# A change to a kernel

A Trainium2 kernel in raw Bass. Each change is traced through the code before it is run; then its result is given, and at the end why.

## The inputs

The reference program's inputs, by name, type and shape:

~~~text
x: float32 [32, 64, 256]
cond_256: float32 [32, 64]
mask_SxS_bk1: bool [64, 64]
L0_cond_Wq: float32 [256, 256]
L0_cond_Wk: float32 [256, 256]
L0_cond_Wv: float32 [256, 256]
L0_cond_Wo: float32 [256, 256]
L0_cond_rms_scale: float32 [256]
L0_cond_Wc: float32 [512, 64]
L0_cond_bc: float32 [512]
L0_ffn_router_w: float32 [8, 256]
L0_ffn_w1: float32 [8, 1024, 256]
L0_ffn_b1: float32 [8, 1024]
L0_ffn_w2: float32 [8, 256, 1024]
L0_ffn_b2: float32 [8, 256]
L1_cond_rms_w: float32 [256]
L1_cond_wg_W: float32 [256, 8]
L1_cond_wg_b: float32 [8]
L1_cond_gg_W: float32 [64, 8]
L1_cond_gg_b: float32 [8]
L1_cond_W1: float32 [8, 256, 512]
L1_cond_b1: float32 [8, 512]
L1_cond_W2: float32 [8, 512, 512]
L1_cond_b2: float32 [8, 512]
L1_cond_W3: float32 [8, 512, 256]
L1_cond_b3: float32 [8, 256]
L1_ffn_norm_w: float32 [256]
L1_ffn_wq: float32 [256, 2048]
L1_ffn_keys: float32 [8, 64, 2, 128]
L1_ffn_expert_down: float32 [4096, 256]
L1_ffn_expert_up: float32 [4096, 256]
~~~

## The kernel

This version passes the check below. Parts that the changes do not touch are left out, as marked.

~~~python
from contextlib import ExitStack
import numpy as np
import concourse.bass as bass
from concourse import mybir
F32 = mybir.dt.float32
BF16 = mybir.dt.bfloat16
U32 = mybir.dt.uint32
I32 = mybir.dt.int32
U8 = mybir.dt.uint8
ALU = mybir.AluOpType
ACT = mybir.ActivationFunctionType
AX = mybir.AxisListType
P = 128
BATCH, SEQ, D = 32, 64, 256
TOK = BATCH * SEQ
NT = TOK // P
KD = D // P
# ... lines 18 to 24 left out
PE_N = PKEYS * PKEYS
# ... lines 26 to 30 left out
NC, G2, SUB = PE_N // P, 2 * P, 16
GROUPS = TOK // G2
SPLIT = 4
PART = PE_N // SPLIT
# ... lines 35 to 50 left out
def memory(nc, root):
# ... lines 52 to 54 left out
    m.banks = root.enter_context(nc.psum_tensor("banks", [P, 8, 512], F32))
# ... lines 56 to 81 left out
    m.rows_in = nc.dram_tensor("rows_in", [TOK, D], F32, kind="Internal").ap()
    m.rows_out = nc.dram_tensor("rows_out", [GT * P, D], F32, kind="Internal").ap()
# ... lines 84 to 102 left out
    m.before = sb("before", [P, NT, NE])
# ... lines 104 to 131 left out
    m.wq, m.wk, m.wv, m.wo = (carve(KD, D) for _ in range(4))
    m.xt = [carve(KD, 512) for _ in range(2)]
    m.qt = [carve(KD, 512) for _ in range(2)]
    m.kt = [carve(KD, 512) for _ in range(2)]
    m.kbd = [carve(KD, 8, SEQ) for _ in range(2)]
# ... lines 137 to 140 left out
    m.vbd = [[carve(8, 2 * DH) for _ in range(2)] for _ in range(3)]
# ... lines 142 to 157 left out
    m.hid = carve(NC, G2)
    m.hidf = m.hid.rearrange("p c t -> p (c t)")
# ... lines 160 to 162 left out
    m.downT = carve(KD, PE_N)
    m.up = carve(NC, D)
    m.wkey = carve(KD, 2 * PH * PKEYS)
    m.xnT = carve(KD, TOK)
    m.iotax = carve(P * SUB // 2).bitcast(BF16).rearrange("p (a t) -> p a t", t=SUB)
    attf = m.att[:, :, :].rearrange("p n d -> p (n d)")
    m.lo, m.hi, m.hw = [], [], []
    for n in range(2):
        o = n * 2048
        m.lo.append(attf[:, o:o + 1024].bitcast(BF16).rearrange("p (a t) -> p a t", t=SUB))
        m.hi.append(attf[:, o + 1024:o + 1280].bitcast(BF16).rearrange("p (a t) -> p a t", t=SUB))
        m.hw.append(attf[:, o + 1280:o + 2048].bitcast(BF16).rearrange("p (m a t) -> p m a t", m=3, t=SUB))
    m.sims, m.rest = [m.ht[0][:, :], m.tokens4[:, :]], m.ht[1][:, :]
# ... lines 176 to 193 left out
    m.prod2 = m.rest.bitcast(BF16).rearrange("p (m n) -> p m n", m=16)
# ... lines 195 to 204 left out
ld_wq ld_wkvo ld_xt0 ld_xt1 ld_mask ld_x ld_small ld_w0 ld_w1 ld_rows ld_bias ld_keys ld_down ld_up
# ... lines 206 to 216 left out
sims_done sims_copied sims_taken packs_ready packs_turned w_copied turn_copied rest_taken kept hot_ready g_done weighed_hid
hid_done gelu_done out0_done out1_done out_added ld_store
# ... lines 219 to 286 left out
    banks, ident = m.banks, m.ident
# ... lines 288 to 374 left out
def attention_dve(e, m, s, own):
    banks = m.banks
# ... lines 377 to 398 left out
    def values(i):
        for bb in range(2):
# ... lines 401 to 407 left out
            for par in range(2):
                half = slice(par * SEQ, (par + 1) * SEQ)
                q = e.tensor_copy(m.vbd[i % 3][bb][half, :, par * DH:(par + 1) * DH],
                                  banks[half, vb, 0:P].rearrange("p (h d) -> p h d", h=8))
# ... lines 412 to 472 left out
    banks = m.banks
# ... lines 474 to 531 left out
    banks = m.banks
# ... lines 533 to 563 left out
    banks = m.banks
# ... lines 565 to 609 left out
    banks, score = m.banks, m.logit
# ... lines 611 to 690 left out
    banks = m.banks
# ... lines 692 to 719 left out
def experts0_pe(e, m, s):
    banks = m.banks
# ... lines 722 to 728 left out
    def outputs(j):
        x = expert_of(e, m, j)
        by = B_Y + j % 2
        e.wait_ge(s["h_gelu"], j + 1)
        if j > 1:
            e.wait_ge(s["ys_ready"], j - 1)
        for c in range(F0 // P):
            q = e.matmul(banks[:, by, 0:D], m.ht[j % 2][:, c * P:(c + 1) * P], m.weights[:, bass.ds(x * REG + 2048 + c * D, D)],
                         start=(c == 0), stop=(c == F0 // P - 1))
        q.then_inc(s["y_done"], 1)
# ... lines 739 to 741 left out
    for j in range(GT):
# ... lines 743 to 747 left out
        for half in range(2):
            for c in range(4 * half, 4 * half + 4):
                for k in range(KD):
                    q = e.matmul(banks[:, B_H + 2 * (j % 2) + half, (c % 4) * P:(c % 4 + 1) * P], w[:, k, c * P:(c + 1) * P],
# ... lines 752 to 757 left out
        else:
            outputs(j - 1)
    outputs(GT - 1)
def experts0_dve(e, m, s, own):
    banks = m.banks
# ... lines 763 to 767 left out
    def outputs(j):
        x = expert_of(e, m, j)
        e.wait_ge(s["y_done"], j + 1)
        if j > 1:
            e.wait_ge(s[f"st_ys{j % 2}"], 16 * (j // 2))
        e.tensor_tensor(m.ys[j % 2][:, :], banks[:, B_Y + j % 2, 0:D], m.ybias_f[:, bass.ds(x * D, D)], ALU.add).then_inc(s["ys_ready"], 1)
    e.wait_ge(s["tiles_ready"], 1)
    inputs(0)
    for j in range(GT):
# ... lines 777 to 782 left out
        if j > 0:
            outputs(j - 1)
    outputs(GT - 1)
def experts0_act(e, m, s):
    banks = m.banks
    for j in range(GT):
# ... lines 789 to 792 left out
        for c in range(8):
            if c % 4 == 0:
                e.wait_ge(s["h_done"], 2 * j + c // 4 + 1)
            q = e.activation(m.ht[n][:, c * P:(c + 1) * P], banks[:, B_H + 2 * n + c // 4, (c % 4) * P:(c % 4 + 1) * P],
                             ACT.Gelu, bias=m.bcol[:, n, c:c + 1])
# ... lines 798 to 863 left out
    banks = m.banks
# ... lines 865 to 907 left out
    banks, score = m.banks, m.logit
# ... lines 909 to 936 left out
def experts1_pe(e, m, s):
    banks = m.banks
# ... lines 939 to 947 left out
    def hidden(j, bank, src, chunks, offset, done):
        w = m.first1[j % FIRST1][:, offset:offset + chunks * M1].rearrange("p (k f) -> p k f", k=chunks)
        for c in range(M1 // P):
            for k in range(chunks):
                q = e.matmul(banks[:, bank, c * P:(c + 1) * P], w[:, k, c * P:(c + 1) * P], src(k),
                             start=(k == 0), stop=(k == chunks - 1))
        q.then_inc(s[done], 1)
# ... lines 955 to 957 left out
    for j in range(GT + 2):
        n, m1, m2 = j % 2, (j - 1) % 2, (j - 2) % 2
        if j < GT:
# ... lines 961 to 964 left out
            hidden(j, A_H1 + n, lambda k: m.xnt[:, n, k, :], KD, 0, "h1_done")
# ... lines 966 to 969 left out
            if j == 2:
                e.wait_ge(s["ld_w1"], 16 * NE)
            e.wait_ge(s["h2_relu"], j - 1)
            if j >= 4:
                e.wait_ge(s["ys1_ready"], j - 3)
            for c in range(M1 // P):
                q = e.matmul(banks[:, A_Y + m2, 0:D], m.ht[m2][:, M1 + c * P:M1 + (c + 1) * P],
                             m.weights[:, bass.ds(x * REG + 3072 + c * D, D)], start=(c == 0), stop=(c == M1 // P - 1))
            q.then_inc(s["y1_done"], 1)
        if 1 <= j <= GT:
            e.wait_ge(s["h1_relu"], j)
            if j > 2:
                e.wait_ge(s["h2_relu"], j - 2)
            hidden(j - 1, A_H2 + m1, lambda k: m.ht[m1][:, k * P:(k + 1) * P], M1 // P, 1024, "h2_done")
def experts1_dve(e, m, s, own):
    banks = m.banks
    def inputs(j):
        e.wait_ge(s["xb_turned"], j + 1)
        if j > 1:
            e.wait_ge(s["h1_done"], j - 1)
        e.tensor_copy(m.xnt[:, j % 2, :, :].rearrange("p c t -> p (c t)"), banks[:, A_X, 0:D]).then_inc(s["xbt_copied"], 1)
    e.wait_ge(s["tiles_ready"], 2)
    inputs(0)
    for j in range(GT + 2):
        n, m1, m2 = j % 2, (j - 1) % 2, (j - 2) % 2
        if j < GT:
            x = expert_of(e, m, j)
            if j > 1:
                e.wait_ge(s["h1_relu"], j - 1)
                e.wait_ge(s["h2_relu"], j - 1)
            e.tensor_copy(m.bcol[:, n, 0:4], m.m1f[:, bass.ds(x * 4, 4)])
            e.tensor_copy(m.bcol[:, n, 4:8], m.m2f[:, bass.ds(x * 4, 4)]).then_inc(s["bcol1_ready"], 1)
            if j + 1 < GT:
                inputs(j + 1)
        if j >= 2:
            x = expert_of(e, m, j - 2)
            e.wait_ge(s["y1_done"], j - 1)
            if j == 2:
                e.wait_ge(s["ld_bias"], 16)
            if j >= 4:
                e.wait_ge(s[f"st_ys{m2}"], 16 * (YS_STORES[m2] + (j - 2) // 2))
            e.tensor_tensor(m.ys[m2][:, :], banks[:, A_Y + m2, 0:D], m.ybias_f[:, bass.ds(x * D, D)], ALU.add
                            ).then_inc(s["ys1_ready"], 1)
        if 1 <= j <= GT:
            e.wait_ge(s["h2_done"], j)
            e.wait_ge(s["bcol1_ready"], j)
            if j > 2:
                e.wait_ge(s["y1_done"], j - 2)
            for c in range(4):
                q = e.tensor_scalar(m.ht[m1][:, M1 + c * P:M1 + (c + 1) * P], banks[:, A_H2 + m1, c * P:(c + 1) * P],
                                    m.bcol[:, m1, 4 + c:5 + c], 0.0, ALU.add, ALU.max)
            q.then_inc(s["h2_relu"], 1)
def experts1_act(e, m, s):
    banks = m.banks
    for j in range(GT):
        n = j % 2
        e.wait_ge(s["h1_done"], j + 1)
        e.wait_ge(s["bcol1_ready"], j + 1)
        if j > 1:
            e.wait_ge(s["h2_done"], j - 1)
        for c in range(4):
            q = e.activation(m.ht[n][:, c * P:(c + 1) * P], banks[:, A_H1 + n, c * P:(c + 1) * P], ACT.Relu, bias=m.bcol[:, n, c:c + 1])
        q.then_inc(s["h1_relu"], 1)
def load_first1(e, m, s, io, j):
    x, w = expert_of(e, m, j), m.first1[j % FIRST1]
    e.dma_start(w[:, 0:1024].rearrange("p (c f) -> p c f", c=KD),
                io["W1"][bass.ds(x, 1), :, :].rearrange("o (c p) f -> p (o c) f", p=P)).then_inc(s[f"ld_second{j % FIRST1}"], 16)
    e.dma_start(w[:, 1024:3072].rearrange("p (c f) -> p c f", c=M1 // P),
                io["W2"][bass.ds(x, 1), :, :].rearrange("o (c p) f -> p (o c) f", p=P)).then_inc(s[f"ld_second{j % FIRST1}"], 16)
def experts1_sp(e, m, s, io):
    e.wait_ge(s["tiles_ready"], 2)
    for j in range(FIRST1):
        load_first1(e, m, s, io, j)
    for j in range(GT):
        if FIRST1 <= j + FIRST1 - 1 < GT and j > 0:
            e.wait_ge(s["h2_done"], j)
            load_first1(e, m, s, io, j + FIRST1 - 1)
        if j == 2 * NT - 1:
            e.wait_ge(s["y1_done"], 2 * NT)
            e.dma_start(m.wqp, io["wqp"]).then_inc(s["ld_keys"], 16)
# ... lines 1050 to 1059 stand in the diff
    e.wait_ge(s["ld_keys"], 32)
    e.wait_ge(s["xbt_copied"], GT)
    e.wait_ge(s["h1_relu"], GT)
    e.wait_ge(s["h2_relu"], GT)
    for c in range(KD):
        for half in range(2):
            for g in range(8):
                q = e.matmul(banks[:, 2 * c + half, g * PKEYS:(g + 1) * PKEYS], m.wqp[:, half * 8 + g, c * P:(c + 1) * P],
                             m.keyp[:, half * 8 + g, :], start=True, stop=True)
            q.then_inc(s["wkey_done"], 1)
    e.wait_ge(s["ys1_ready"], GT)
    for i in range(NT):
        if i == 4:
            for half in range(4):
                similar_pe(e, m, s, half // 2, half % 2)
        e.wait_ge(s["scaled_n"], i + 1)
        if i > 1:
            e.wait_ge(s["xn_ready"], i - 1)
        for c in range(KD):
            q = e.transpose(banks[:, 4 + i % 2, c * P:(c + 1) * P], m.att[:, i, c * P:(c + 1) * P], m.ident[:, :])
        q.then_inc(s["n_turned"], 1)
def norms_act(e, m, s):
    for c in range(KD):
        for half in range(2):
            e.wait_ge(s["wkey_done"], 2 * c + half + 1)
            e.copy(m.wkey[:, c, half * 512:(half + 1) * 512], m.banks[:, 2 * c + half, :]).then_inc(s["wkey_copied"], 1)
    for n in range(2):
        e.wait_ge(s[f"st_ys{n}"], 2 * 16 * YS_STORES[n])
    def group(q):
        root_act(e, s, m.rms[:, 4 * q:4 * q + 4], 3 + q)
        for i in range(4 * q, 4 * q + 4):
            e.wait_ge(s["n_turned"], i + 1)
            for c in range(KD):
                x = e.activation(m.xnT[:, c, i * P:(i + 1) * P], m.banks[:, 4 + i % 2, c * P:(c + 1) * P],
                                 ACT.Copy, scale=m.normw[:, c:c + 1])
            x.then_inc(s["xn_ready"], 1)
    for i in range(NT):
        e.wait_ge(s["mixed"], NT + i + 1)
        if i > 1:
            e.wait_ge(s["squared"], 2 * NT + i - 1)
        e.activation(m.ys[i % 2][:, :], m.att[:, i, :], ACT.Square, accum_out=m.ssq[:, i:i + 1]).then_inc(s["squared"], 1)
        if i % 4 == 0 and i:
            group(i // 4 - 1)
            if i == 4:
                for half in range(4):
                    similar_act(e, m, s, half // 2, half % 2)
    group(NT // 4 - 1)
def norms_dve(e, m, s, own, selection):
    e.tensor_copy(m.gate[:, :, :], m.top8[:, :, 0:TOPK])
    def edges():
        e.wait_ge(s["y1_done"], GT)
        for k in range(16):
            e.memset(m.ta[:, k, :], float(FIRST[k]))
            e.memset(m.tm[:, k, :], float(k))
            e.memset(m.td[:, k, :], float(FIRST[k] - FIRST[k - 1]) if k else 0.0).then_inc(*own.up())
        e.wait_ge(own.sem, own.n)
    def group(q):
        e.wait_ge(s["squared"], 2 * NT + 4 * q + 4)
        scale_sums_dve(e, s, m.rms[:, 4 * q:4 * q + 4], m.ssq[:, 4 * q:4 * q + 4], 1e-5, own)
        invert_dve(e, s, m.rms[:, 4 * q:4 * q + 4], 3 + q, own)
        for i in range(4 * q, 4 * q + 4):
            e.tensor_scalar(m.att[:, i, :], m.att[:, i, :], m.rms[:, i:i + 1], None, ALU.mult).then_inc(s["scaled_n"], 1)
    edges()
    for i in range(NT):
        mix_landed(e, s, i, 0, 1)
        e.tensor_scalar(m.att[:, i, :], m.mixb2[(2 * i) % 8], m.gate[:, i, 0:1], None, ALU.mult).then_inc(*own.up())
        e.wait_ge(own.sem, own.n)
        mix_landed(e, s, i, 1, 1)
        e.scalar_tensor_tensor(m.att[:, i, :], m.mixb2[(2 * i + 1) % 8], m.gate[:, i, 1:2], m.att[:, i, :], ALU.mult, ALU.add
                               ).then_inc(s["mixed"], 1)
# ... lines 1130 to 1136 stand in the diff
        e.wait_ge(s["mixed"], NT + i + 1)
        o = c % SPLIT * PART
        if c < SPLIT:
            e.dma_start(m.downT[:, :, o:o + PART], io["downT"][:, o:o + PART].rearrange("(k p) n -> p k n", p=P)
                        ).then_inc(s["ld_down"], 16)
        else:
            e.dma_start(m.up[:, o // P:(o + PART) // P, :], io["up"][o:o + PART, :].rearrange("(c p) n -> p c n", p=P)
                        ).then_inc(s["ld_up"], 16)
def iotax_pool(e, m, s):
    e.wait_ge(s["y1_done"], GT)
    e.iota(m.iotax, [[1, P], [0, SUB]], base=0, channel_multiplier=0, allow_small_or_imprecise_dtypes=True).then_inc(s["iotax_ready"], 1)
def similar_pe(e, m, s, i, half):
    k = 2 * i + half
    if k == 0:
        e.wait_ge(s["wkey_copied"], 4)
    else:
        e.wait_ge(s["sims_copied"], k)
    e.wait_ge(s["xn_ready"], i + 1)
    for c in range(KD):
        q = e.matmul(m.banks[:, B_SIM, :], m.xnT[:, c, i * P:(i + 1) * P], m.wkey[:, c, half * 512:(half + 1) * 512],
                     start=(c == 0), stop=(c == KD - 1))
    q.then_inc(s["sims_done"], 1)
def similar_act(e, m, s, i, half):
    e.wait_ge(s["sims_done"], 2 * i + half + 1)
    if i > 1:
        e.wait_ge(s["sims_taken"], i - 1)
    e.copy(m.sims[i % 2][:, half * 512:(half + 1) * 512], m.banks[:, B_SIM, :]).then_inc(s["sims_copied"], 1)
def select_dve(e, m, s, own, i):
    def top16(vals, idxs, src, spare):
        n = src.shape[1]
        first, marked, second = [], [], []
        for g in range(n):
            e.max(vals(g)[:, 0:8], src[:, g, :]).then_inc(*own.up())
            first.append(own.n)
            yield
        for g in range(n):
            e.wait_ge(own.sem, first[g])
            e.max_index(idxs(g)[:, 0:8], vals(g)[:, 0:8], src[:, g, :])
            yield
        for g in range(n):
            e.match_replace(spare[:, g, :], vals(g)[:, 0:8], src[:, g, :], -3e38).then_inc(*own.up())
            marked.append(own.n)
            yield
        for g in range(n):
            e.wait_ge(own.sem, marked[g])
            e.max(vals(g)[:, 8:16], spare[:, g, :]).then_inc(*own.up())
            second.append(own.n)
            yield
        for g in range(n):
            e.wait_ge(own.sem, second[g])
            q = e.max_index(idxs(g)[:, 8:16], vals(g)[:, 8:16], spare[:, g, :])
            if g < n - 1:
                yield
        q.then_inc(*own.up())
        yield
        return own.n
    e.wait_ge(s["sims_copied"], 2 * i + 2)
    picked = yield from top16(lambda g: m.top[:, g * 16:(g + 1) * 16], lambda g: m.topi[:, g * 16:(g + 1) * 16],
                              m.sims[i % 2].rearrange("p (g k) -> p g k", k=PKEYS), m.rest.rearrange("p (g k) -> p g k", k=PKEYS))
    e.wait_ge(own.sem, picked)
    tp = m.top.rearrange("p (h s r) -> p h s r", h=PH, s=2)
    for a0, na, nb in BLOCKS:
        sh = [P, PH, na, nb]
        q = e.tensor_tensor(m.cand[:, :, FIRST[a0]:FIRST[a0 + na]].rearrange("p h (a b) -> p h a b", a=na),
                            bcast(tp[:, :, 0, a0:a0 + na], "p h (a o) -> p h a o", sh, o=1),
                            bcast(tp[:, :, 1, 0:nb], "p h (o b) -> p h o b", sh, o=1), ALU.add)
    q.then_inc(*own.up())
    paired = own.n
    e.tensor_copy(m.key_f, m.topi).then_inc(s["sims_taken"], 1)
    e.wait_ge(s["sims_taken"], i + 1)
    kf = m.key_f.rearrange("p (h s m) -> p s m h", h=PH, s=2)
    for half in range(2):
        e.tensor_copy(m.di[:, half, 0, :], kf[:, half, 0, :])
        q = e.tensor_tensor(m.di[:, half, 1:16, :], kf[:, half, 1:16, :], kf[:, half, 0:15, :], ALU.subtract)
    q.then_inc(*own.up())
    e.wait_ge(own.sem, paired)
    picked = yield from top16(lambda h: m.w16[:, h * 16:(h + 1) * 16], lambda h: m.j16[:, h * 16:(h + 1) * 16], m.cand, m.cand2)
    e.wait_ge(own.sem, picked)
    turned = lambda a: a.rearrange("p (h r) -> p r h", h=PH)
    e.tensor_copy(m.jh.rearrange("p (r h) -> p r h", h=PH), turned(m.j16)).then_inc(*own.up())
    placed = own.n
    if i > 0:
        e.wait_ge(s["packs_turned"], i)
    e.tensor_scalar(m.packs[:, 0:P].rearrange("p (r h) -> p r h", h=PH), turned(m.w16), 0.0, None, ALU.max)
    by_rank = lambda a: a.rearrange("p m (r h) -> p m r h", h=PH)
    every_rank = lambda a: bcast(a, "p m (o h) -> p m o h", [P, 16, 16, PH], o=1)
    def compare(position, edge):
        e.tensor_tensor(by_rank(m.cmp), bcast(position, "p (o r h) -> p o r h", [P, 16, 16, PH], o=1, h=PH),
                        every_rank(edge), ALU.is_ge).then_inc(*own.up())
    def products(dst, steps):
        e.tensor_tensor(by_rank(dst), by_rank(m.cmp), every_rank(steps), ALU.mult).then_inc(*own.up())
        return own.n
    def halve(src, dst, w, ready):
        e.wait_ge(own.sem, ready)
        if w > 1:
            e.tensor_tensor(dst[:, 0:w, :], src[:, 0:2 * w:2, :], src[:, 1:2 * w:2, :], ALU.add).then_inc(*own.up())
        else:
            e.tensor_tensor(dst, src[:, 0, :], src[:, 1, :], ALU.add).then_inc(*own.up())
        return own.n
    yield
    e.wait_ge(own.sem, placed)
    compare(m.jh, m.ta)
    yield
    e.wait_ge(own.sem, own.n)
    b, k = products(m.prod, m.td), products(m.prod2, m.di[:, 0, :, :])
    yield
    b, k = halve(m.prod, m.sum8, 8, b), halve(m.prod2, m.cmp, 8, k)
    yield
    b, k = halve(m.sum8, m.prod, 4, b), halve(m.cmp, m.prod2, 4, k)
    yield
    b, k = halve(m.prod, m.sum8, 2, b), halve(m.prod2, m.cmp, 2, k)
    yield
    b, k = halve(m.sum8, m.bh, 1, b), halve(m.cmp, m.i1h, 1, k)
    yield
    e.wait_ge(own.sem, b)
    e.tensor_tensor(m.bh, m.jh, m.bh, ALU.subtract).then_inc(*own.up())
    column = own.n
    e.wait_ge(own.sem, k)
    e.tensor_scalar(m.q_h, m.i1h, float(PKEYS // 2), None, ALU.is_ge).then_inc(*own.up())
    upper = own.n
    yield
    e.wait_ge(own.sem, column)
    compare(m.bh, m.tm)
    compared = own.n
    e.wait_ge(own.sem, upper)
    e.scalar_tensor_tensor(m.packs[:, P:2 * P], m.q_h, -float(PKEYS // 2), m.i1h, ALU.mult, ALU.add)
    yield "chain"
    e.wait_ge(own.sem, compared)
    b = products(m.prod, m.di[:, 1, :, :])
    yield "chain"
    for src, dst, w in ((m.prod, m.sum8, 8), (m.sum8, m.prod, 4), (m.prod, m.sum8, 2), (m.sum8, m.i2h, 1)):
        b = halve(src, dst, w, b)
        yield "chain"
    e.wait_ge(own.sem, b)
    e.scalar_tensor_tensor(m.packs[:, 2 * P:3 * P], m.q_h, float(PKEYS), m.i2h, ALU.mult, ALU.add).then_inc(s["packs_ready"], 1)
def rest_parts_dve(e, m, s, own, i):
    wpart = m.wpart[i % 2]
    e.wait_ge(s["turn_copied"], i + 1)
    e.tensor_tensor(m.wres[:, 0, :], m.banks[:, B_TR, 0:P], wpart[:, 0, :], ALU.subtract).then_inc(s["rest_taken"], 1)
    yield
    e.wait_ge(s["rest_taken"], i + 1)
    e.tensor_copy(wpart[:, 1, :], m.wres[:, 0, :]).then_inc(*own.up())
    made = own.n
    yield
    e.wait_ge(own.sem, made)
    e.tensor_tensor(m.wres[:, 1, :], m.wres[:, 0, :], wpart[:, 1, :], ALU.subtract).then_inc(*own.up())
    made = own.n
    yield
    e.wait_ge(own.sem, made)
    e.tensor_copy(wpart[:, 2, :], m.wres[:, 1, :]).then_inc(s["kept"], 1)
def advance(work, n):
    for _ in range(n):
# ... lines 1289 to 1316 stand in the diff
        if i > 0:
            e.wait_ge(s["rest_taken"], i)
        for k in range(3):
            x = e.transpose(banks[:, B_TR, k * P:(k + 1) * P], m.packs[:, k * P:(k + 1) * P], m.ident[:, :])
        x.then_inc(s["packs_turned"], 1)
    def spread(i, k):
        n, step = k % 2, NS * i + k
        e.wait_ge(s["hot_ready"], step + 1)
        if step > 1:
            e.wait_ge(s["weighed_hid"], step - 1)
        for t in range(SUB):
            for part in range(3):
# ... lines 1329 to 1385 stand in the diff
        cols = slice(k * SUB, (k + 1) * SUB)
        one = lambda a, w: bcast(a, "p (o t) -> p o t", [P, w, SUB], o=1)
        e.wait_ge(s["kept"], i + 1)
        if step == 0:
            e.wait_ge(s["iotax_ready"], 1)
            e.wait_ge(s["n_turned"], NT)
        elif step > 1:
            e.wait_ge(s["g_done"], step - 1)
        e.tensor_tensor(m.hi[n], m.iotax[:, 0:NC, :], one(m.turn[i % 2][:, 0, cols], NC), ALU.is_equal).then_inc(*own.up())
        e.tensor_tensor(m.lo[n], m.iotax, one(m.turn[i % 2][:, 1, cols], P), ALU.is_equal)
        e.wait_ge(own.sem, own.n)
        e.tensor_tensor(m.hw[n], bcast(m.hi[n], "p (o a) t -> p o a t", [P, 3, NC, SUB], o=1),
                        bcast(m.wpart[i % 2][:, :, cols], "p m (o t) -> p m o t", [P, 3, NC, SUB], o=1), ALU.mult
                        ).then_inc(s["hot_ready"], 1)
# ... lines 1400 to 1440 stand in the diff
    for i in range(NT):
        e.wait_ge(s["out_added"], i + 1)
        e.dma_start(out[i * P:(i + 1) * P, :], m.x_sb[:, i, :]).then_inc(s["ld_store"], 16)
    e.wait_ge(s["ld_store"], 16 * NT)
def build(nc, io, out):
    with ExitStack() as root:
        m, s = memory(nc, root), semaphores(nc, root)
        dve, act, pool = Own(s["dve_own"]), Own(s["act_own"]), Own(s["pool_own"])
        smalls = loads_sp(nc.sync, m, s, io)
        def pool_program(e):
            constants_pool(e, m, s, pool)
            experts0_pool(e, m, s)
            mix_pool(e, m, s, m.mixb, 0)
            experts1_pool(e, m, s)
            mix_pool(e, m, s, m.mixb2, 1)
            iotax_pool(e, m, s)
        def sp_program(e):
            attention_sp(e, m, s, io)
            store_rows_sp(e, m, s, m.att, "att_modulated", 0)
            e.wait_ge(s["logits_done"], NT)
            for x in range(NE - NA, NE):
                load_last0(e, m, s, io, x)
            experts0_sp(e, m, s, io)
            mix0_sp(e, m, s, io)
            experts1_sp(e, m, s, io)
            norms_sp(e, m, s, io)
            keyed_sp(e, m, s, out)
        def pe_program(e):
            attention_pe(e, m, s)
            modulation_pe(e, m, s, smalls)
            route_pe(e, m, s, 0)
            experts0_pe(e, m, s)
            gating_pe(e, m, s)
            route_pe(e, m, s, 1)
            experts1_pe(e, m, s)
            norms_pe(e, m, s)
            keyed_pe(e, m, s)
        def dve_program(e):
            attention_dve(e, m, s, dve)
            modulation_dve(e, m, s, dve)
            route_dve(e, m, s, 0, dve)
            gates0_dve(e, m, s, dve)
            experts0_dve(e, m, s, dve)
            mix0_dve(e, m, s, dve)
# ... lines 1485 to 1493 stand in the diff
            gates0_act(e, m, s)
            experts0_act(e, m, s)
            gating_act(e, m, s)
            experts1_act(e, m, s)
            norms_act(e, m, s)
            keyed_act(e, m, s)
        pool_program(nc.gpsimd)
        sp_program(nc.sync)
        pe_program(nc.tensor)
        dve_program(nc.vector)
        act_program(nc.scalar)
def layout(i):
    A = {k: np.asarray(v) for k, v in i.items()}
    x = A["x"].reshape(TOK, D)
    def cols(b):
        return b.reshape(NE, -1, P).transpose(2, 0, 1)
    order = np.arange(PE_N).reshape(2, PKEYS // 2, PKEYS).transpose(1, 0, 2).reshape(-1)
    wv = A["L0_cond_Wv"].T.reshape(D, HEADS // 2, 2, DH)
    d = dict(
        x=x, xT=x.T, mask=A["mask_SxS_bk1"].view(np.uint32), condT=A["cond_256"].T,
        wqT=A["L0_cond_Wq"].T, wkT=A["L0_cond_Wk"].T, woT=A["L0_cond_Wo"].T,
        wvT=wv.transpose(0, 2, 1, 3).reshape(D, D),
        rms_scale=A["L0_cond_rms_scale"].reshape(1, D), wcT=A["L0_cond_Wc"].T, bc=A["L0_cond_bc"].reshape(1, 2 * D),
        routerT=A["L0_ffn_router_w"].T, w1T=A["L0_ffn_w1"].transpose(0, 2, 1), b1=cols(A["L0_ffn_b1"]),
        w2T=A["L0_ffn_w2"].transpose(0, 2, 1), b2=A["L0_ffn_b2"],
        rms_w=A["L1_cond_rms_w"].reshape(KD, P).T, wg_W=A["L1_cond_wg_W"], wg_b=A["L1_cond_wg_b"].reshape(1, NE),
        gg_W=A["L1_cond_gg_W"], gg_b=A["L1_cond_gg_b"].reshape(1, NE),
        W1=A["L1_cond_W1"], m1=cols(A["L1_cond_b1"]), W2=A["L1_cond_W2"], m2=cols(A["L1_cond_b2"]),
        W3=A["L1_cond_W3"], m3=A["L1_cond_b3"], norm_w=A["L1_ffn_norm_w"].reshape(KD, P).T,
        wqp=A["L1_ffn_wq"].reshape(D, 2 * PH, PDK).transpose(2, 1, 0),
        keysT=A["L1_ffn_keys"].transpose(3, 0, 2, 1).reshape(PDK, 2 * PH, PKEYS),
        downT=A["L1_ffn_expert_down"][order].T, up=A["L1_ffn_expert_up"][order],
    )
    return {k: np.ascontiguousarray(v) for k, v in d.items()}
def kernel(**inputs):
    from concourse import bacc
    from concourse.bass_utils import run_bass_kernel_spmd
    arrays = layout(inputs)
    nc = bacc.Bacc("TRN2", target_bir_lowering=False, num_devices=1)
    io = {n: nc.dram_tensor(f"in_{n}", a.shape, mybir.dt.from_np(a.dtype), kind="ExternalInput").ap()
          for n, a in arrays.items()}
    out = nc.dram_tensor("out_0", [TOK, D], F32, kind="ExternalOutput").ap()
    build(nc, io, out)
    r = run_bass_kernel_spmd(nc, [{f"in_{n}": a for n, a in arrays.items()}], core_ids=[0])
    return r.results[0]["out_0"].reshape(BATCH, SEQ, D)
~~~

## The check

Each version is built for the chip and then run in the instruction-level simulator with its race detector on. The run must end, and the outputs must be finite and agree with the reference within bounds. A version can fail by a data race, a semaphore race, a deadlock, NaN or inf, wrong values, a read of memory that it has not written, or a refusal by the build. The simulator fills memory that was never written with NaN and refuses most reads of bytes that still belong to an earlier tile. The race detector takes semaphore waits and drains, with what follows from them, as order. Queue order serves between TensorE's matmuls and transposes, except in the row-tile case below; on another engine it does not order a compute instruction's write after an earlier compute instruction's read, whatever the distance. It also counts as data races, when nothing orders them, two engines on one PSUM bank and 32-partition quadrant, reads included; two matmuls from different row tiles of one tiling mode into one bank and quadrant; and two Pool instructions in which different Q7 cores both read or both write the same 16 partitions, the cores being counted from each operand's start partition. A wait on an engine's compute instruction covers its earlier compute instructions. Most reads of SBUF or PSUM bytes last written under another tensor's name are refused, padding included.

## Change 1, to the kernel above

~~~diff
--- before.py
+++ after.py
@@ -1050,10 +1050,12 @@
             e.dma_start(m.keyp, io["keysT"]).then_inc(s["ld_keys"], 16)
         store_ys_sp(e, m, s, j, "ys1_ready")
 B_SIM, B_HID, B_G, B_OUT, B_TR = 0, 1, 3, 5, 7
-NQ, NS = NC // 2, P // SUB
-TURN_FIRST = [4] + [13] * (GROUPS - 1)
-SIMILAR_AT = (12, 13, 14, 15)
-TURN_SECOND = 2
+NQ, NS = 8, P // SUB
+CQ = NC // NQ
+SIMILAR_AT = (2, 3)
+TURN_AT = 5
+NEXT_QUOTA = (24, 24, 6, 6, 200)
+LATER_QUOTA = (0, 0, 0, 0, 0, 24, 24, 24)
 WEIGHTS_AT = (3, 5, 7, 8, 9, 10, 11, 12)
 def norms_pe(e, m, s):
     banks = m.banks
@@ -1130,7 +1132,7 @@
         if i % 4 == 0 and i:
             group(i // 4 - 1)
         if i > 4:
-            advance(selection, 32)
+            advance(selection, 10)
     group(NT // 4 - 1)
 def norms_sp(e, m, s, io):
     for c, i in enumerate(WEIGHTS_AT):
@@ -1289,28 +1291,30 @@
         next(work, None)
 def keyed_pe(e, m, s):
     banks = m.banks
-    def outputs(g, n, q):
+    def outputs(i, q):
         if q == 0:
-            e.wait_ge(s["ld_up"], 16 * SPLIT)
-            e.wait_ge(s["weighed_hid"], NS * (2 * g + n + 1))
-            if g > 0:
-                e.wait_ge(s["out_added"], 2 * (g - 1) + n + 1)
-        for c in (2 * q, 2 * q + 1):
-            x = e.matmul(banks[:, B_OUT + n, 0:D], m.hid[:, c, n * P:(n + 1) * P], m.up[:, c, :],
+            e.wait_ge(s["weighed_hid"], NS * (i + 1))
+            if i == 0:
+                e.wait_ge(s["ld_up"], 16 * SPLIT)
+            if i > 1:
+                e.wait_ge(s["out_added"], i - 1)
+        for c in range(CQ * q, CQ * (q + 1)):
+            x = e.matmul(banks[:, B_OUT + i % 2, 0:D], m.hid[:, c, i % 2 * P:(i % 2 + 1) * P], m.up[:, c, :],
                          start=(c == 0), stop=(c == NC - 1))
-        x.then_inc(s[f"out{n}_done"], 1)
-    def hidden(g, q):
-        k, b = NQ * g + q, B_HID + q % 2
+        x.then_inc(s[f"out{i % 2}_done"], 1)
+    def hidden(i, q):
+        k = NQ * i + q
+        b = B_HID + k % 2
         if k == 0:
             e.wait_ge(s["ld_down"], 16 * SPLIT)
             e.wait_ge(s["wkey_copied"], 4)
             e.wait_ge(s["xn_ready"], NT)
         if k > 1:
             e.wait_ge(s["gelu_done"], k - 1)
-        for h in range(2):
+        for h in range(CQ):
             for c in range(KD):
-                x = e.matmul(banks[:, b, h * G2:(h + 1) * G2], m.downT[:, c, (2 * q + h) * P:(2 * q + h + 1) * P],
-                             m.xnT[:, c, g * G2:(g + 1) * G2], start=(c == 0), stop=(c == KD - 1))
+                x = e.matmul(banks[:, b, h * P:(h + 1) * P], m.downT[:, c, (CQ * q + h) * P:(CQ * q + h + 1) * P],
+                             m.xnT[:, c, i * P:(i + 1) * P], start=(c == 0), stop=(c == KD - 1))
         x.then_inc(s["hid_done"], 1)
     def turn_over(i):
         e.wait_ge(s["packs_ready"], i + 1)
@@ -1329,57 +1333,50 @@
                 x = e.matmul(banks[:, B_G + n, t * NC:(t + 1) * NC], m.lo[n][:, :, t], m.hw[n][:, part, :, t],
                              start=(part == 0), stop=(part == 2))
         x.then_inc(s["g_done"], 1)
-    for g in range(GROUPS):
-        i0, i1 = 2 * g, 2 * g + 1
-        hidden(g, 0)
-        hidden(g, 1)
-        for q in range(NQ):
-            if g > 0:
-                for n in range(2):
-                    outputs(g - 1, n, q)
-            if 0 < q < NQ - 1:
-                hidden(g, q + 1)
-            if q == TURN_FIRST[g]:
-                turn_over(i0)
-            if q in SIMILAR_AT and g + 1 < GROUPS:
-                half = SIMILAR_AT.index(q)
-                similar_pe(e, m, s, i0 + 2 + half // 2, half % 2)
-        for step in range(2 * NS):
-            spread(i0 + step // NS, step % NS)
-            if step == TURN_SECOND:
-                turn_over(i1)
-    for n in range(2):
-        for q in range(NQ):
-            outputs(GROUPS - 1, n, q)
+    for q in range(NQ):
+        hidden(0, q)
+    turn_over(0)
+    for i in range(NT):
+        for k in range(NS):
+            spread(i, k)
+            if i > 0:
+                outputs(i - 1, k)
+            if i + 1 < NT:
+                hidden(i + 1, k)
+                if k == TURN_AT:
+                    turn_over(i + 1)
+            if i + 2 < NT and k in SIMILAR_AT:
+                similar_pe(e, m, s, i + 2, SIMILAR_AT.index(k))
+    for q in range(NQ):
+        outputs(NT - 1, q)
 def keyed_act(e, m, s):
     banks = m.banks
-    def gelu(g, q):
-        k = NQ * g + q
+    def gelu(i, q):
+        k, slot = NQ * i + q, slice(i % 2 * P, (i % 2 + 1) * P)
         e.wait_ge(s["hid_done"], k + 1)
-        if g > 0:
-            for n in range(2):
-                e.wait_ge(s[f"out{n}_done"], NQ * (g - 1) + q + 1)
-        elif q == 0:
+        if i > 1:
+            e.wait_ge(s[f"out{i % 2}_done"], NQ * (i // 2 - 1) + q + 1)
+        elif k == 0:
             e.wait_ge(s["mixed"], 2 * NT)
-        e.activation(m.hid[:, 2 * q:2 * q + 2, :].rearrange("p c t -> p (c t)"), banks[:, B_HID + q % 2, :], ACT.Gelu
-                     ).then_inc(s["gelu_done"], 1)
+        e.activation(m.hid[:, CQ * q:CQ * (q + 1), slot], banks[:, B_HID + k % 2, :].rearrange("p (c t) -> p c t", c=CQ),
+                     ACT.Gelu).then_inc(s["gelu_done"], 1)
     def turn_over(i):
         e.wait_ge(s["packs_turned"], i + 1)
         if i > 1:
-            e.wait_ge(s["weighed_hid"], NS * (i // 2 * 2))
+            e.wait_ge(s["weighed_hid"], NS * (i - 1))
         e.copy(m.wpart[i % 2][:, 0, :], banks[:, B_TR, 0:P])
         e.copy(m.turn[i % 2].rearrange("p a n -> p (a n)"), banks[:, B_TR, P:3 * P]).then_inc(s["turn_copied"], 1)
-    for g in range(GROUPS):
-        i0 = 2 * g
-        for q in range(NQ):
-            gelu(g, q)
-            if q == TURN_FIRST[g]:
-                turn_over(i0)
-            if q in SIMILAR_AT and g + 1 < GROUPS:
-                half = SIMILAR_AT.index(q)
-                similar_act(e, m, s, i0 + 2 + half // 2, half % 2)
-        turn_over(i0 + 1)
-def keyed_dve(e, m, s, own, selection):
+    for q in range(NQ):
+        gelu(0, q)
+    turn_over(0)
+    for i in range(NT - 1):
+        for k in range(NS):
+            gelu(i + 1, k)
+            if k == TURN_AT:
+                turn_over(i + 1)
+            if i + 2 < NT and k in SIMILAR_AT:
+                similar_act(e, m, s, i + 2, SIMILAR_AT.index(k))
+def keyed_dve(e, m, s, own, selections):
     banks = m.banks
     def spread(i, k):
         n, step = k % 2, NS * i + k
@@ -1400,41 +1397,36 @@
     def weigh(i, k):
         t0 = (i % 2) * P + k * SUB
         e.wait_ge(s["g_done"], NS * i + k + 1)
-        e.wait_ge(s["gelu_done"], NQ * (i // 2 + 1))
+        e.wait_ge(s["gelu_done"], NQ * (i + 1))
         e.tensor_tensor(m.hid[:, :, t0:t0 + SUB], m.hid[:, :, t0:t0 + SUB],
                         banks[:, B_G + k % 2, :].rearrange("p (t c) -> p c t", c=NC), ALU.mult).then_inc(s["weighed_hid"], 1)
     def add_out(i):
         e.wait_ge(s[f"out{i % 2}_done"], NQ * (i // 2 + 1))
         e.tensor_tensor(m.x_sb[:, i, :], m.x_sb[:, i, :], banks[:, B_OUT + i % 2, 0:D], ALU.add).then_inc(s["out_added"], 1)
-    def beginning(i):
-        yield from rest_parts_dve(e, m, s, own, i)
-        yield
-        spread(i, 0)
-        yield
-        spread(i, 1)
-    for g in range(GROUPS):
-        i0, i1 = 2 * g, 2 * g + 1
-        second, begun = select_dve(e, m, s, own, i1), beginning(i0)
-        for kind in selection:
-            if kind == "chain":
-                advance(second, 16)
-        for kind in second:
-            if kind == "chain":
-                next(begun, None)
-        advance(begun, 6)
-        rest = rest_parts_dve(e, m, s, own, i1)
-        if g + 1 < GROUPS:
-            selection = select_dve(e, m, s, own, i0 + 2)
-        for step in range(2 * NS):
-            weigh(i0 + step // NS, step % NS)
-            if step + 2 < 2 * NS:
-                spread(i0 + (step + 2) // NS, (step + 2) % NS)
-            if step < 2 and g > 0:
-                add_out(i0 - 2 + step)
-            if TURN_SECOND < step < TURN_SECOND + 3:
-                advance(rest, 2)
-            if step > TURN_SECOND + 2 and g + 1 < GROUPS:
-                advance(selection, 2)
+    for kind in selections[0]:
+        if kind == "chain":
+            advance(selections[1], 6)
+    rest = rest_parts_dve(e, m, s, own, 0)
+    for _ in rest:
+        advance(selections[1], 6)
+    for k in range(2):
+        spread(0, k)
+    for i in range(NT):
+        if i + 1 < NT:
+            rest = rest_parts_dve(e, m, s, own, i + 1)
+        for k in range(NS):
+            weigh(i, k)
+            if k == 0 and i > 1:
+                add_out(i - 2)
+            if k + 2 < NS:
+                spread(i, k + 2)
+            elif i + 1 < NT:
+                advance(rest, 9)
+                spread(i + 1, k + 2 - NS)
+            if k < len(NEXT_QUOTA) and i + 1 < NT:
+                advance(selections[i + 1], NEXT_QUOTA[k])
+            if i + 2 < NT:
+                advance(selections[i + 2], LATER_QUOTA[k])
     add_out(NT - 2)
     add_out(NT - 1)
 def keyed_sp(e, m, s, out):
@@ -1485,9 +1477,9 @@
             gating_dve(e, m, s, dve)
             route_dve(e, m, s, 1, dve)
             experts1_dve(e, m, s, dve)
-            selection = select_dve(e, m, s, dve, 0)
-            norms_dve(e, m, s, dve, selection)
-            keyed_dve(e, m, s, dve, selection)
+            selections = [select_dve(e, m, s, dve, i) for i in range(NT)]
+            norms_dve(e, m, s, dve, selections[0])
+            keyed_dve(e, m, s, dve, selections)
         def act_program(e):
             attention_act(e, m, s, act)
             modulation_act(e, m, s, act)
~~~

### Trace

1. Hunks in order.
 - Constants: `NQ` goes from `NC // 2` to 8, with `CQ = NC // NQ`; `SIMILAR_AT`, `TURN_AT` and the two quotas are new.
 - `norms_dve`: advances the selection by 10, not 32.
 - `keyed_pe`: `outputs` and `hidden` go per tile `i` instead of per pair of tiles; banks B_OUT + i%2 and B_HID + k%2; the loop is one flat software pipeline.
 - `keyed_act`: `gelu` writes half of `m.hid` per tile; the wait in `turn_over` becomes NS*(i-1).
 - `keyed_dve`: a list of selections, a new loop, `weigh` waits `NQ * (i + 1)`.
 - `dve_program`: builds NT generators.

2. Sizes. `m.wkey` halves of 512 with eight groups give PKEYS = 64, so PE_N = 4096, NC = 32, CQ = 4, NS = 8, NT = 16. `hidden` writes `h * P:(h + 1) * P` for h 0..3, which is 512 fp32, exactly one bank. `CQ * q + h` tops out at 31. Each of the four column groups opens with start and finishes before the next opens, so the clearing of bits over the bank (the Trainium skill's PSUM page) harms no open sum. `outputs` keeps a group open across a whole tile, but in bank 5 or 6, where no other matmul falls meanwhile.

3. Bank B_HID. Can `hidden` number k overwrite bank k%2 before its reader is through? It waits `gelu_done` >= k-1, which is gelu number k-2. ACT issues gelus in the same numbering. At k = 127 the wait is 126, gelu 125, same parity. Ordered. Bank use from the norms phase is covered by `wkey_copied` 4 and `xn_ready` NT at k = 0.

4. `m.hid` slots. gelu(i,q) writes chunks 4q..4q+3 of slot i%2. For i = 2, q = 0 it waits `out0_done` >= 8*0+1, which is outputs(0,0), the reader of those chunks; for i = 15, q = 7 it is 8*6+8 = 56 on out1, the end of tile 13. outputs(i,0) itself waited `weighed_hid` 8(i+1), so every in-place `weigh` of that tile is earlier. Tiles 0 and 1 need only the older contents gone: k = 0 waits `mixed` 2*NT, and the later gelus sit behind that wait on ACT. `weigh(i, k)` waits `gelu_done` 8(i+1), all eight gelus of tile i, while ACT writes the other slot.

5. B_OUT. outputs(i,0) for i > 1 waits `out_added` >= i-1, meaning add_out(i-2), the last reader of that bank. add_out(i) waits 8*(i//2+1): for i = 0, 8 on out0; for i = 15, 64 on out1. Eight increments per tile, eight tiles per parity: 64. In the DVE loop, trips i = 2..15 add tiles 0..13, and the tail adds 14 and 15. `keyed_sp` sees 16.

6. B_TR and the turned packs. PE's transpose for tile i waits `rest_taken` i; DVE's reading instruction waited `turn_copied`, so ACT's reads of that bank are also earlier. ACT's `turn_over(i)` writes `wpart[i%2]` and `turn[i%2]` after `weighed_hid` 8(i-1), that is weigh(i-2,7); it waited for g_done of that step, so every spread of tile i-2 is finished. DVE's own writes to `wpart[:, 1..2]` come after `turn_copied` i+1 and inherit this order. The single `m.wres`: rest(i+1) starts at k = 6 of trip i, after spread(i,0) waited `kept` i+1. Closed.

7. Does the DVE generator order break single buffers of `select_dve`? A selection has 80 yields for the first top16, 40 for the second, about 14 after. select(i+2) gets 24 steps at k = 5, 6, 7 of trip i: 72. In trip i+1 it gets 24, 24, 6, 6, 200: finished at k = 4, before select(i+3) starts at k = 5. So they do not overlap, save 0 and 1.
 There select(1) runs six steps per "chain" of select(0), at most 36, plus 3*6 = 18 during `rest`: 54, below 80. It therefore touches `top`, `topi` and `m.rest` only. The remaining chain of select(0) uses `prod`, `sum8`, `di`, `i2h`; `prod2` (alias of `m.rest`) was last read by the halving whose count k was waited before `i1h` was used. `top` and `topi` readers were waited through `paired` and `sims_taken`.
 The tail `packs` instruction reads `q_h` and `i2h` without an own increment; the next selection waits `packs_turned` before rewriting those, which needs `packs_ready`. No gap.

8. `sims` buffers. similar(i+2) runs at k = 2, 3 of trip i; ACT waits `sims_taken` i+1, which select(i) raised before trip i. select(i+2) starts at k = 5 and waits `sims_copied` 2i+6; those copies need only PE and ACT to reach k = 3. PE's bank 0 wait `sims_copied` k continues from 4 at tile 2, the norms phase having made four copies.

9. Deadlock at the tightest place, trip i, k = 5. PE turn_over(i+1) waits `packs_ready` i+2. DVE gives it at k = 4, needing weigh(i,4), hence PE spread(i,4), already issued. ACT sits in turn_over(i+1) after gelu(i+1,5); that gelu needs outputs(i-1,5) and hidden(i+1,5), both ahead of PE's turn. DVE at k = 6 does weigh(i,6) and then rest(i+1). weigh(i,6) needs spread(i,6), after PE's turn, whose hot tiles DVE issued at k = 4. Then rest needs `turn_copied` i+2, which follows. At k = 5 DVE needs spread(i,5), ahead of the turn. No cycle.
 Start: PE does hidden(0,0..7) and the turn; ACT mirrors it; DVE completes select(0), which waits nothing of PE beyond the norms. select(1) reaches `packs_turned` 1 only in trip 0, later than turn 0.
 End: trip 15 has no hidden, turn or similar on any engine; ACT's range NT-1 matches PE's `i + 1 < NT`. outputs(15,0) needs `weighed_hid` 128 and `out_added` 14, given in trip 15.

10. B_G and hot tiles. spread step waits keep the global step, with NS even, so parity holds across tiles. DVE spreads run two steps ahead in order: (0,0), (0,1), then k+2, then tile i+1's 0 and 1 at k = 6, 7. `g_done` step-1 needed at spread(i+1,0) is weigh(i,6)'s own count, just waited. Step 0 still waits `n_turned` NT before overwriting `m.att`.

11. Fewer steps in norms: 11 * 10 = 110, so select(0) ends in `keyed_dve`; its constants `ta`, `tm`, `td` were waited in `edges`. Operands: ACT Gelu reads one bank viewed as 4 x 128 and writes a strided SBUF view; both have one partition step, legal.

12. The placements of `wres`, `prod`, `cand` and `turn` are left out; an alias harmless only under the old interleaving cannot be excluded. The riskiest new access is gelu(i) rewriting half of `m.hid`, closed by `e.wait_ge(s[f"out{i % 2}_done"], NQ * (i // 2 - 1) + q + 1)`. Nothing printed fails; a pass is the forecast.

Verdict before the run: it passes the check (chance of passing: 83 in 100).

### Result

The version passed the check. It also gave the right result on a Trainium2 chip.

## Why change 1 passed

A near version deadlocked:

~~~text
DeadlockException: Deadlock detected!
simulate(): machine quiescent with 5 timeline(s) still parked — deadlock:
  Core 0: DVE waits for PE, PE waits for DVE.
  Core 0: DVE is stuck at I-23633 (TensorTensor, kernel.py:1405): out0_done (Sem221) is 2 and must be >= 8. PE I-10866 (Matmult, kernel.py:1302) would add 1, but comes 52 instructions after I-10814, where PE is stuck; 61 more instructions would add to it.
  Core 0: PE is stuck at I-10814 (EventSemaphore, just before kernel.py:1333): hot_ready (Sem216) is 10 and must be >= 11. DVE I-23639 (TensorTensor, kernel.py:1394) would add 1, but comes 4 instructions after I-23633, where DVE is stuck; 117 more instructions would add to it.
[cut]
~~~

From that version to this one:

~~~diff
--- before.py
+++ after.py
@@ -1417,6 +1417,6 @@
         for k in range(NS):
             weigh(i, k)
-            if k == 0 and i > 0:
-                add_out(i - 1)
+            if k == 0 and i > 1:
+                add_out(i - 2)
             if k + 2 < NS:
                 spread(i, k + 2)
@@ -1428,4 +1428,5 @@
             if i + 2 < NT:
                 advance(selections[i + 2], LATER_QUOTA[k])
+    add_out(NT - 2)
     add_out(NT - 1)
 def keyed_sp(e, m, s, out):
~~~

The easiest break was a cross-engine cycle at `add_out`. On the PE, trip i issues `spread(i, k)` and then `outputs(i - 1, k)`. Eight output increments per tile therefore finish only after the trip's last spread, and each spread waits `hot_ready`, which the DVE raises.

The near version called `add_out(i - 1)` at k = 0. In trip 1 that waits `out0_done` >= 8*(0//2+1) = 8. The DVE had issued `spread(1, 0)` and `spread(1, 1)`, so `hot_ready` was 10 and PE had issued outputs(0, 0) and outputs(0, 1): `out0_done` 2. PE's next spread is step 10, needing 11, from the DVE's `spread(1, 2)`, which stands behind the parked `add_out`. Both numbers match the message.

Here `if k == 0 and i > 1: add_out(i - 2)` waits for outputs(i-2, 7), issued in PE trip i-1. The wait in `weigh(i, 0)` on `g_done` 8i+1 already follows it on PE's queue, so no new cycle can form. The lag needs two tail calls, `add_out(NT - 2)` and `add_out(NT - 1)`. PE's `out_added` >= i-1 before outputs(i, 0) is met by add_out(i-2) in DVE trip i, before PE needs it in trip i+1.

The deciding rule is the one that the message applies: each queue issues in order and waits hold everything behind them.

The trace in hindsight. Steps 3 to 6 and 9 carry the pass, and their counts hold on recounting. Step 9 says "No cycle" without testing `add_out`, whose wait is the one that locked the near version; step 5 only counts its waits and trips, so the main risk was half closed. Step 1 calls `SIMILAR_AT` new, but the old code had it with four entries. Step 7 is false in "touches `top`, `topi` and `m.rest` only": the first `top16` of select(1) also reads `m.sims[1]`; 54 steps stay below 80 all the same, and no instruction in that stretch of select(0) writes those buffers by name. Its list for the remaining chain also leaves out `m.cmp`, which `products` reads, and `q_h` and `packs` of the last instruction. Whether any of these share bytes depends on left-out placements; the race detector reported nothing. Step 12 rests on left-out lines for `wres`, `prod`, `cand` and `turn`; the simulator pass shows no race there, and the chip's result was right.

To carry over. When a software pipeline is re-cut per tile, take each consumer's wait for a whole tile of results and check that the producer's instructions before that tile's end need nothing issued behind the wait.
